# A change to a kernel

A Trainium2 kernel in raw Bass. Each change is traced through the code before it is run; then its result is given, and at the end why.

## The inputs

From the reference program:

~~~python
kernel_name = 'mk_conv_seq_d4_conv_nchw256_r2_b2a622'
~~~

The reference program's inputs, by name, type and shape:

~~~text
x: float32 [4, 128, 32, 32]
L0_conv_Wq: float32 [32, 128]
L0_conv_Wk: float32 [32, 128]
L0_conv_Wv: float32 [32, 128]
L0_conv_Wp: float32 [128, 32]
L1_conv_w1: float32 [32, 128]
L1_conv_bn1_g: float32 [32]
L1_conv_bn1_b: float32 [32]
L1_conv_bn1_m: float32 [32]
L1_conv_bn1_v: float32 [32]
L1_conv_woff: float32 [27, 32, 3, 3]
L1_conv_boff: float32 [27]
L1_conv_w2: float32 [32, 32, 3, 3]
L1_conv_dcn_b: float32 [32]
L1_conv_bn2_g: float32 [32]
L1_conv_bn2_b: float32 [32]
L1_conv_bn2_m: float32 [32]
L1_conv_bn2_v: float32 [32]
L1_conv_w3: float32 [128, 32]
L1_conv_bn3_g: float32 [128]
L1_conv_bn3_b: float32 [128]
L1_conv_bn3_m: float32 [128]
L1_conv_bn3_v: float32 [128]
L2_conv_wq: float32 [16, 128]
L2_conv_bq: float32 [16]
L2_conv_wk: float32 [16, 128]
L2_conv_bk: float32 [16]
L2_conv_wv: float32 [128, 128]
L2_conv_bv: float32 [128]
L2_conv_gamma: float32 [1, 128, 1, 1]
L3_conv_gn_w: float32 [128]
L3_conv_gn_b: float32 [128]
L3_conv_Wq: float32 [128, 128]
L3_conv_bq: float32 [128]
L3_conv_Wk: float32 [128, 128]
L3_conv_bk: float32 [128]
L3_conv_Wv: float32 [128, 128]
L3_conv_bv: float32 [128]
L3_conv_Wp: float32 [128, 128]
L3_conv_bp: float32 [128]
~~~

## The kernel

This version passes the check below. Parts that the changes do not touch are left out, as marked.

~~~python
import numpy as np
import concourse.bass as bass
from concourse import mybir
from contextlib import ExitStack
BATCH, C, H, W = 4, 128, 32, 32
N = H * W
P = 128
TILES = N // P
ROWS = P // W
HALF = 512
R = 32
QK2 = C // 8
TAPS = 9
CORNERS = 4
# ... lines 15 to 21 left out
OFFS = 3 * TAPS
TAPS_A_TURN = 3
TURNS = TAPS // TAPS_A_TURN
TR = TAPS_A_TURN * R
# ... lines 26 to 43 left out
def build(nc, x_dram, weights_dram, out_dram):
    fp32, fp32r, bf16, int32 = mybir.dt.float32, mybir.dt.float32r, mybir.dt.bfloat16, mybir.dt.int32
    ALU, ACT, X = mybir.AluOpType, mybir.ActivationFunctionType, mybir.AxisListType.X
# ... lines 47 to 49 left out
    with ctx:
# ... lines 51 to 56 left out
        def wt(name, rows=P):
            a, b = AT[name]
            return wts[0:rows, a:b]
        ident = wt("ident")
        xall = sb("xall", [P, BATCH, N])
        x3 = sb("x3", [P, N])
        h3 = sb("h3", [P, N])
        o3T = h3[:, :].rearrange("p (t c) -> p t c", c=C)
        q_stack = [sb(f"q_stack{n}", [P, N], fp32r) for n in range(2)]
        k_stack = [sb(f"k_stack{n}", [P, N], fp32r) for n in range(2)]
# ... lines 67 to 70 left out
        vT = sb("vT", [P, TILES, C + 1])
        expT = sb("expT", [P, TILES, N])
        inv0 = sb("inv0", [P, TILES])
        inv = sb("inv", [P, TILES])
        oT = sb("oT", [P, TILES, C])
        bn_std = sb("bn_std", [P, 3])
        bn_s = sb("bn_s", [P, 3])
# ... lines 78 to 83 left out
        probsT = sb("probsT", [P, N])
        at = 0
# ... lines 86 to 97 left out
        h2 = sb("h2", [P, HALF // 2])
        x2_sum = oT[:, :, :].rearrange("p t c -> p (t c)")
# ... lines 100 to 107 left out
        q3 = offs4 = sb("q3_offs4", [P, N])
        k3 = sb("k3", [P, N])
        v3T = sb("v3T", [P, TILES, C])
        u3 = sb("u3", [P, C])
# ... lines 112 to 114 left out
        neg_max3 = sb("neg_max3", [P, TILES])
        denom3 = sb("denom3", [P, TILES])
        inv3 = sb("inv3", [P, TILES])
        probs = sb("probs", [P, 2, N])
# ... lines 119 to 123 left out
        pa, pq, pc, pd = pb("pa"), pb("pq"), pb("pc"), pb("pd")
        a0, a1 = pa[:, 0:HALF], pa[:, HALF:N]
        b0, b1 = pq[:, 0:HALF], pq[:, HALF:N]
        c0, c1 = pc[:, 0:HALF], pc[:, HALF:N]
        d0, d1 = pd[:, 0:HALF], pd[:, HALF:N]
# ... lines 129 to 131 left out
        x_in = [sem(f"x_in{b}") for b in range(BATCH)]
# ... lines 133 to 148 left out
        off_mm, off_read, mask_exp = sem("off_mm"), sem("off_read"), sem("mask_exp")
# ... lines 150 to 157 left out
        w2_mm, h2_ready, w3_mm = sem("w2_mm"), sem("h2_ready"), sem("w3_mm")
        x2_added, x2_ready = sem("x2_added"), sem("x2_ready")
        qk2_mm = sem("qk2_mm")
        k2_high, k2_ready = sem("k2_high"), sem("k2_ready")
        q2_high, q2_ready = sem("q2_high"), sem("q2_ready")
        k2_copied = sem("k2_copied")
        v2_mm, v2_ready = sem("v2_mm"), sem("v2_ready")
        s2_mm, max2_done = sem("s2_mm"), sem("max2_done")
        shift2_ready, shift2_mm, shift2_done = sem("shift2_ready"), sem("shift2_mm"), sem("shift2_done")
        t2_mm, exp2_done = sem("t2_mm"), sem("exp2_done")
        o2_mm, o2_norm, tr2_mm = sem("o2_mm"), sem("o2_norm"), sem("tr2_mm")
        x3_base = sem("x3_base")
        mom_ready, g_mm = sem("mom_ready"), sem("g_mm")
        gvar_ready, gstd_ready, h3_ready = sem("gvar_ready"), sem("gstd_ready"), sem("h3_ready")
        k3_mm, k3_ready = sem("k3_mm"), sem("k3_ready")
        q3_mm, q3_ready = sem("q3_mm"), sem("q3_ready")
        v3_mm, v3_ready = sem("v3_mm"), sem("v3_ready")
        s3_mm, max3_done, exp3_done = sem("s3_mm"), sem("max3_done"), sem("exp3_done")
        inv3_done, pt_mm, pt_copied = sem("inv3_done"), sem("pt_mm"), sem("pt_copied")
        o3_mm, o3_norm, tr3_mm = sem("o3_mm"), sem("o3_norm"), sem("tr3_mm")
        x3s_ready = sem("x3s_ready")
        y_ready, y_out = sem("y_ready"), sem("y_out")
        block = ctx.enter_context(nc.Block())
        def half(h):
            return slice(h * HALF, (h + 1) * HALF)
        def tile(t):
            return slice(t * P, (t + 1) * P)
        def quarter(c, n=1):
            return slice(c * R, (c + n) * R)
        def s0_pair(b, t):
            return pa if b else (pa, pc)[t % 2]
        def shift0_bank(b, h):
            return (a0, a1)[h] if b else d0
        def v0_bank(b):
            return (c1 if b else d1)[:, 0:TILES * R]
        def e0_bank(j):
            return (b0, b1)[j % 2]
        def o0_bank(b, h):
            return c0 if b else (c0, c1)[h]
# ... lines 197 to 201 left out
            return outs_before(b) + (h + 1) * (2 if b else 1)
        def p0_bank(b, i):
            return c1 if b else (pd, pq)[i][:, :]
        def tr0_bank(b, i):
# ... lines 206 to 220 stand in the diff
            sp.dma_start(wts[:, FIRST:WIDTH], weights_dram[:, FIRST:WIDTH]).then_inc(weights_in, 16)
            for b in range(2, BATCH):
                sp.dma_start(xall[:, b, :], x_view[b]).then_inc(x_in[b], 16)
            for b in range(BATCH):
# ... lines 225 to 230 left out
            for b in range(BATCH):
                for h in range(2):
                    sp.wait_ge(y_ready, 2 * b + h + 1)
                    sp.dma_start(out_view[b, :, half(h)], y[:, half(h)]).then_inc(y_out, 16)
            sp.wait_ge(y_out, 32 * BATCH)
            for n in range(2):
                sp.wait_ge(tab_out[n], 32 * (BATCH // 2))
        @block.gpsimd
        def _(pool):
            for b in range(BATCH):
                pool.wait_ge(rows_ready, b + 1)
                pool.wait_ge(tab_out[b % 2], 32 * (b // 2) + 32)
                for t in range(TILES):
                    if b:
                        pool.wait_ge(slot_free, TILES * (b - 1) + t + 1)
                    for k in range(TAPS):
                        at = t * TAPS + k
                        nc.gpsimd.indirect_dma_start(
                            got[:, t, k, :], None, tables[b % 2],
                            bass.IndirectOffsetOnAxis(ap=rows_all[:, b, at:at + 1], axis=0)).then_inc(got_sem[t], 16)
        @block.tensor
        def _(pe):
            def l0_qk(b, h):
# ... lines 254 to 256 left out
                elif h == 0:
# ... lines 258 to 261 left out
                nc.tensor.matmul(pa[:, half(h)], wt("wqk0"), xall[:, b, half(h)], start=True, stop=True).then_inc(qk0_mm, 1)
            def l0_v(b):
# ... lines 264 to 272 left out
                for j in range(TILES):
                    last = nc.tensor.matmul(v0_bank(b)[:, j * R:(j + 1) * R], xall[:, b, tile(j)], wt("wv0"),
                                            start=True, stop=True)
                last.then_inc(v0_mm, 1)
            def scores(t, stack, pair, done):
                for h in range(2):
                    last = nc.tensor.matmul(pair[:, half(h)], q_stack[stack][0:3 * R, tile(t)],
                                            k_stack[stack][0:3 * R, half(h)], start=True, stop=True)
                last.then_inc(done, 1)
# ... lines 282 to 290 left out
            def shift_rows(h, bank, done):
                for t in range(4 * h, 4 * h + 4):
                    last = nc.tensor.matmul(bank[3 * R:4 * R, (t - 4 * h) * P:(t - 4 * h + 1) * P], shift[:, t, :],
                                            ident16[:, :], start=True, stop=True)
                last.then_inc(done, 1)
# ... lines 296 to 302 left out
            def shifted_scores(h, j, stack, bank, done):
                nc.tensor.matmul(bank, k_stack[stack][:, tile(j)], q_stack[stack][:, half(h)], start=True, stop=True)\
                    .then_inc(done, 1)
# ... lines 306 to 314 left out
            def l0_values(b, h, g):
# ... lines 316 to 323 left out
                for n in range(2):
                    j = 2 * g + n
                    last = nc.tensor.matmul(o0_bank(b, h)[2 * R * n:2 * R * (n + 1), :], vT0[:, j, :], expT[:, j, half(h)],
                                            start=g == 0, stop=g == TILES // 2 - 1)
                if g == TILES // 2 - 1:
                    last.then_inc(o0_mm, 1)
            def l0_out(b, i):
                tiles = out_tiles(b, i)
                pe.wait_ge(o4_copied, 2 * b + tiles[0] // 4 + 1)
                if b:
                    pe.wait_ge(x1_ready, outs_before(b) + i)
                    pe.wait_ge(v0_ready, min(b + 2, BATCH))
                    pe.wait_ge(tab_copied, 3 * b)
                for n, t in enumerate(tiles):
                    last = nc.tensor.matmul(p0_bank(b, i)[:, 2 * n * P:2 * n * P + P + 1], o4[:, tile(t)], wt("wp0"),
                                            start=True, stop=True)
                last.then_inc(p0_mm, 1)
            def l0_turn(b, i):
                pe.wait_ge(n0_done, outs_before(b) + i + 1)
                for n, t in enumerate(out_tiles(b, i)):
                    last = nc.tensor.transpose(tr0_bank(b, i)[:, tile(n)], on4[:, t, :], ident)
                last.then_inc(tr0_mm, 1)
            def l1_conv1(b, h):
# ... lines 347 to 349 left out
                if b and h == 0:
                    pe.wait_ge(off_read, b)
                if b and h:
                    pe.wait_ge(cells_done, 2 * CORNERS * b + CORNERS)
                nc.tensor.matmul(conv1_bank(b, h), wt("w1"), xall[:, b, half(h)], start=True, stop=True).then_inc(conv1_mm, 1)
            def l1_table(b, n):
                if n == 0:
                    pe.wait_ge(cells_done, 2 * CORNERS * b + 2 * CORNERS)
                    pe.wait_ge(v0_ready, min(b + 2, BATCH) if b else 1)
                if b or n:
                    pe.wait_ge(tab_copied, 3 * b + n)
                for k in PIECES[n]:
                    last = nc.tensor.transpose(c1[:, k % 4 * P:(k % 4 + 1) * P], strided[:, k, :], ident)
                last.then_inc(tab_mm, 1)
            def l1_offsets(b, h):
# ... lines 365 to 367 left out
                for n, (oy, ox) in enumerate(PLACES):
                    last = nc.tensor.matmul(conv1_bank(b, h)[quarter(n), :], wt("woff")[:, quarter(n)],
                                            cells[:, h * H // 2 + oy:(h + 1) * H // 2 + oy, ox:ox + W],
                                            start=True, stop=True)
                last.then_inc(off4_mm, 1)
            def l1_offsets_turn(b):
                pe.wait_ge(off4_copied, 2 * b + 2)
                for t in range(TILES):
                    last = nc.tensor.matmul(d0[:, t * OFFS:(t + 1) * OFFS], offs4[:, tile(t)], wt("osum"),
                                            start=True, stop=True)
                last.then_inc(off_mm, 1)
            def l1_turn(b, t):
# ... lines 380 to 382 left out
                if b and t == 0:
                    pe.wait_ge(h2_ready, b)
                if b or t:
                    pe.wait_ge(st_copied, TILES * b + t)
                for g in range(TURNS):
                    last = nc.tensor.transpose(d1[0:TR, g * P:(g + 1) * P], samples[:, t % 2, g * TR:(g + 1) * TR], ident)
# ... lines 389 to 394 stand in the diff
                                                samplesT[:, g, c * N // 4:(c + 1) * N // 4],
                                                start=g == 0, stop=g == TURNS - 1)
                last.then_inc(w2_mm, 1)
            def l1_conv3(b):
                pe.wait_ge(h2_ready, b + 1)
# ... lines 400 to 469 stand in the diff
                nc.tensor.matmul(c1[:, 0:C], wt("wvT3"), wt("wp3"), start=True, stop=True)
                nc.tensor.matmul(c1[:, C:C + 1], wt("wp3"), wt("bv3"), start=True, stop=True).then_inc(setup_pe, 1)
            def l3_groups(b):
                pe.wait_ge(mom_ready, b + 1)
# ... lines 474 to 520 stand in the diff
                    l0_qk(0, h)
                l0_v(0)
                for t in range(6):
                    l0_scores(0, t)
# ... lines 525 to 634 left out
            def between():
                b = BATCH - 1
# ... lines 637 to 644 left out
                for t in range(4, TILES):
                    l1_turn(0, t)
            def second_begin(b):
                for h in range(2):
# ... lines 649 to 655 stand in the diff
                for j in range(TILES):
                    l2_shifted(b, 0, j)
                    if j == 1:
                        l2_scores(b, 6)
# ... lines 660 to 678 left out
                l2_values(b, 7)
                l2_turn(b, 1)
                l3_groups(b)
                for h in range(2):
# ... lines 683 to 698 stand in the diff
                        second_begin(b + 1)
                    l3_values(b, t)
                    if more and t == 5:
# ... lines 702 to 705 left out
            for b in range(1, BATCH):
# ... lines 707 to 711 left out
            for b in range(BATCH):
                second_step(b)
        @block.scalar
        def _(act):
            def copy(to, bank):
                return nc.scalar.activation(to, bank, ACT.Copy)
            def load_table(function, n):
                nc.scalar.activation(table_load[:, n:n + 1], wt("ones"), function)
            def l0_qk(b, h):
# ... lines 721 to 723 left out
                nc.scalar.activation(q_stack[b % 2][0:2 * R, half(h)], pa[0:2 * R, half(h)], ACT.Copy, scale=float(R) ** -0.5)\
                    .then_inc(q0_high, 1)
                copy(k_stack[b % 2][quarter(0), half(h)], pa[quarter(3), half(h)])
                copy(k_stack[b % 2][quarter(2), half(h)], pa[quarter(2), half(h)]).then_inc(k0_high, 1)
            def l0_v(b):
# ... lines 729 to 731 left out
                copy(vT0[:, :, 0:R], v0_bank(b).rearrange("p (j r) -> p j r", r=R)).then_inc(v0_ready, 1)
            def l0_shift(b, h):
                act.wait_ge(shift0_mm, 2 * b + h + 1)
                copy(q_stack[b % 2][quarter(3), half(h)], shift0_bank(b, h)[quarter(3), :]).then_inc(shift0_done, 1)
            def l0_exp(b, h, j):
# ... lines 737 to 739 left out
                nc.scalar.activation(expT[:, j, half(h)], e0_bank(j), ACT.Exp).then_inc(exp0_done, 1)
            def l0_values(b, h):
# ... lines 742 to 744 left out
                copy(o4[:, half(h)], o0_bank(b, h)).then_inc(o4_copied, 1)
            def l1_cells(b, h):
# ... lines 747 to 749 left out
                for c in range(CORNERS):
                    dy, dx = c // 2, c % 2
                    at = slice(1 - dy + h * H // 2, 1 - dy + (h + 1) * H // 2)
                    nc.scalar.activation(cells[quarter(c), at, 1 - dx:1 - dx + W],
                                         conv1_bank(b, h)[quarter(c), :].rearrange("p (a b) -> p a b", b=W), ACT.Relu,
                                         bias=bn_t[quarter(c), 0:1], scale=bn_s[quarter(c), 0:1]).then_inc(cells_done, 1)
            def l1_table(b, n):
# ... lines 757 to 760 left out
                copy(tabS[:, b % 2, first:first + chunks, :],
                     c1[:, 0:chunks * P].rearrange("p (k d) -> p k d", d=P)).then_inc(tab_copied, 1)
            def l1_offsets(b, h):
                act.wait_ge(off4_mm, 2 * b + h + 1)
                nc.scalar.activation(offs4[:, half(h)], conv1_bank(b, h), ACT.Identity, bias=wt("boff"))\
                    .then_inc(off4_copied, 1)
            def l1_mask(b):
                act.wait_ge(off_read, b + 1)
                nc.scalar.activation(mexp[:, :, :], offs[:, :, YX:OFFS], ACT.Exp, scale=-1.0).then_inc(mask_exp, 1)
            def l1_turn(b, t):
                act.wait_ge(st_mm, TILES * b + t + 1)
                copy(samplesT[:, :, tile(t)], d1[0:TR, 0:TURNS * P].rearrange("p (g n) -> p g n", g=TURNS))\
                    .then_inc(st_copied, 1)
            def l1_conv2(b):
                act.wait_ge(w2_mm, b + 1)
                nc.scalar.activation(h2[:, :], d1[:, 0:N // 4], ACT.Relu, bias=bn_t[:, 1:2], scale=bn_s[:, 1:2])\
                    .then_inc(h2_ready, 1)
            def l1_end(b, h):
                act.wait_ge(x2_added, 2 * b + h + 1)
                nc.scalar.activation(xall[:, b, half(h)], x2_sum[:, half(h)], ACT.Relu, bias=bn_t[:, 2:3])\
                    .then_inc(x2_ready, 1)
# ... lines 782 to 794 stand in the diff
                    act.wait_ge(h3_ready, 2 * b)
# ... lines 796 to 802 stand in the diff
                        act.wait_ge(o0_mm, 2 * BATCH)
# ... lines 804 to 810 stand in the diff
            def l3_deviation(b):
                act.wait_ge(gvar_ready, b + 1)
                nc.scalar.activation(gstd[:, :], gvar[:, :], ACT.Sqrt).then_inc(gstd_ready, 1)
            def l3_residual(b):
                act.wait_ge(mom_ready, b + 1)
                if b:
                    act.wait_ge(y_out, 32 * b)
                nc.scalar.activation(y[:, :], x3[:, :], ACT.Identity, bias=bp3s[:, :], scale=2.0 ** -0.5)\
# ... lines 819 to 843 stand in the diff
                l0_v(0)
                l0_shift(0, 0)
                for j in range(TILES):
# ... lines 847 to 867 left out
            def first_step(b):
                more, before = b + 1 < BATCH, b >= 2
# ... lines 870 to 913 left out
            def between():
                b = BATCH - 1
# ... lines 916 to 926 left out
                l1_turn(0, 7)
            def second_begin(b):
                for h in range(2):
# ... lines 930 to 936 stand in the diff
                    l2_exp(b, 0, j)
                l2_shift(b, 1)
                for j in range(TILES):
# ... lines 940 to 946 left out
                load_table(ACT.Exp, 2 * b + 1)
                l3_residual(b)
                for h in range(2):
                    l3_k(b, h)
                for h in range(2):
                    l3_v(b, h)
                l3_exp(b, 0)
                l3_exp(b, 1)
# ... lines 955 to 961 stand in the diff
                        l3_exp(b, t + 2)
                    if more and t == 5:
                        l1_conv2(b + 1)
                    if more and t == 6:
                        for h in range(2):
                            l1_end(b + 1, h)
                    if more and t == 7:
                        second_begin(b + 1)
                l3_values(b, TILES - 1)
            for h in range(2):
                act.dma_start(xall[:, 0, half(h)], x_view[0, :, half(h)]).then_inc(x0_in[h], 16)
            act.dma_start(xall[:, 1, :], x_view[1]).then_inc(x_in[1], 16)
            act.wait_ge(setup_dve, 1)
            nc.scalar.activation(bn_std[:, :], bn_std[:, :], ACT.Sqrt).then_inc(setup_sqrt, 1)
            load_table(ACT.Exp, 2 * BATCH)
# ... lines 977 to 979 left out
            for b in range(1, BATCH):
# ... lines 981 to 986 left out
            for b in range(BATCH):
                second_step(b)
        @block.vector
        def _(dve):
            def low_part(stack, c, bank, at, h, before, op, done):
                nc.vector.scalar_tensor_tensor(stack[quarter(c), half(h)], bank[quarter(at), half(h)], before,
                                               stack[quarter(at), half(h)].bitcast(fp32), op, ALU.subtract)\
                    .then_inc(done, 1)
            def maximum(t, pair, done):
                nc.vector.tensor_reduce(neg_max[:, t:t + 1], pair[:, :], axis=X, op=ALU.max, negate=True)\
                    .then_inc(done, 1)
# ... lines 998 to 1004 left out
            def l0_qk(b, h):
                dve.wait_ge(q0_high, 2 * b + h + 1)
                low_part(q_stack[b % 2], 2, pa, 1, h, float(R) ** -0.5, ALU.mult, q0_ready)
# ... lines 1008 to 1012 left out
            def l0_norm(b, i):
# ... lines 1014 to 1016 left out
                bank = p0_bank(b, i).rearrange("p (t c) -> p t c", c=2 * P)
# ... lines 1018 to 1022 left out
            def l0_add(b, i):
# ... lines 1024 to 1026 left out
                nc.vector.tensor_tensor(own, tr0_bank(b, i), own, ALU.add).then_inc(x1_ready, 1)
            def l1_rows(b):
                dve.wait_ge(off_mm, b + 1)
                nc.vector.tensor_copy(offs[:, :, :], d0[:, 0:TILES * OFFS].rearrange("p (t k) -> p t k", k=OFFS))\
                    .then_inc(off_read, 1)
# ... lines 1032 to 1036 left out
                nc.vector.tensor_scalar(low[:, :, :], yx[:, :, :], 0.5, ROUND, ALU.add, ALU.add)
# ... lines 1038 to 1040 left out
                nc.vector.scalar_tensor_tensor(rows_all[:, b, :].rearrange("p (t k) -> p t k", k=TAPS),
                                               low[:, :, 0:TAPS], float(CELLS), low[:, :, TAPS:YX],
                                               ALU.mult, ALU.add).then_inc(rows_ready, 1)
            def l1_corners(b):
                nc.vector.scalar_tensor_tensor(frac[:, :, :], yx[:, :, :], 1.0, low[:, :, :], ALU.add, ALU.subtract)
                dve.drain()
                nc.vector.tensor_scalar(rest[:, :, :], frac[:, :, :], -1.0, 1.0, ALU.mult, ALU.add)
                dve.wait_ge(mask_exp, b + 1)
                nc.vector.tensor_scalar(mask[:, :, :], mexp[:, :, :], 1.0, None, ALU.add)
# ... lines 1050 to 1052 left out
                for dy, part in enumerate((rest, frac)):
                    nc.vector.tensor_tensor(wy[:, dy, :, :], part[:, :, 0:TAPS], mask[:, :, :], ALU.mult)
                dve.drain()
                to = corner_w[:, b, :, :].rearrange("p t (k c) -> p t k c", c=CORNERS)
                for c in range(CORNERS):
                    nc.vector.tensor_tensor(to[:, :, :, c], wy[:, c // 2, :, :], (rest, frac)[c % 2][:, :, TAPS:YX], ALU.mult)
                dve.drain()
            def l1_weigh(b, t):
                dve.wait_ge(got_sem[t], 16 * TAPS * (b + 1))
                nc.vector.tensor_tensor(weighed[:, :, :].rearrange("p k (c r) -> p (k c) r", r=R),
                                        got[:, t, :, :].rearrange("p k (c r) -> p (k c) r", r=R),
                                        corner_w[:, b, t, :].rearrange("p (k a) -> p k a", a=1)
                                        .to_broadcast([P, TAPS * CORNERS, R]), ALU.mult).then_inc(slot_free, 1)
# ... lines 1066 to 1068 left out
            def l1_add(b, t):
                if TILES * b + t >= 2:
                    dve.wait_ge(st_mm, TILES * b + t - 1)
                nc.vector.tensor_tensor(weighed[:, :, 0:2 * R], weighed[:, :, 0:2 * R], weighed[:, :, 2 * R:4 * R], ALU.add)
                dve.drain()
                nc.vector.tensor_tensor(samples[:, t % 2, :].rearrange("p (k r) -> p k r", r=R), weighed[:, :, 0:R],
                                        weighed[:, :, R:2 * R], ALU.add).then_inc(sample_ready, 1)
                dve.drain()
            def l1_samples(b, t):
                l1_weigh(b, t)
# ... lines 1079 to 1097 stand in the diff
            def l2_end(b, h):
# ... lines 1099 to 1105 stand in the diff
                nc.vector.tensor_tensor(gbv2[:, :], wt("bv2"), wt("gamma"), ALU.mult)
                nc.vector.tensor_scalar(bq3s[:, :], wt("bq3"), float(C) ** -0.5, None, ALU.mult)
                dve.wait_ge(setup_act, 1)
                nc.vector.tensor_scalar(bp3s[:, :], c1[:, C:C + 1], wt("bp3"), 2.0 ** -0.5, ALU.add, ALU.mult)\
                    .then_inc(setup_act, 1)
            def l3_moments(b):
# ... lines 1112 to 1114 left out
                nc.vector.scalar_tensor_tensor(mom[:, 1:2], mom[:, 0:1], mom[:, 0:1], mom[:, 1:2], ALU.mult, ALU.add)\
                    .then_inc(mom_ready, 1)
            def l3_variance(b):
                dve.wait_ge(g_mm, b + 1)
                nc.vector.tensor_copy(gmom[:, :], b1[:, 0:2])
                dve.drain()
                nc.vector.tensor_scalar(gsq[:, :], gmom[:, 0:1], gmom[:, 0:1], EPS, ALU.mult, ALU.subtract)
                dve.drain()
                nc.vector.tensor_tensor(gvar[:, :], gmom[:, 1:2], gsq[:, :], ALU.subtract).then_inc(gvar_ready, 1)
            def l3_norm(b):
# ... lines 1125 to 1127 left out
                nc.vector.tensor_tensor(gscale[:, :], gscale[:, :], wt("gn_w"), ALU.mult)
                dve.drain()
                nc.vector.tensor_tensor(gbias[:, :], gmom[:, 0:1], gscale[:, :], ALU.mult)
                dve.drain()
                nc.vector.tensor_tensor(gbias[:, :], wt("gn_b"), gbias[:, :], ALU.subtract)
                dve.drain()
                for h in range(2):
                    nc.vector.tensor_scalar(h3[:, half(h)], x3[:, half(h)], gscale[:, :], gbias[:, :], ALU.mult, ALU.add)\
                        .then_inc(h3_ready, 1)
            def l3_q(b, h):
                dve.wait_ge(q3_mm, 2 * b + h + 1)
                nc.vector.tensor_scalar(q3[:, half(h)], pa[:, half(h)], float(C) ** -0.5, bq3s[:, :], ALU.mult, ALU.add)\
# ... lines 1140 to 1146 stand in the diff
                nc.vector.reciprocal(inv3[:, t:t + 1], denom3[:, t:t + 1]).then_inc(inv3_done, 1)
            def l3_end(b, h):
# ... lines 1149 to 1155 stand in the diff
                    l0_qk(0, h)
                for t in range(4):
                    l0_max(0, t)
                shift_parts(0, shift0_ready)
# ... lines 1160 to 1177 left out
            def first_step(b):
                more, before = b + 1 < BATCH, b >= 2
# ... lines 1180 to 1210 left out
            def between():
# ... lines 1212 to 1218 left out
                l1_corners(BATCH - 1)
# ... lines 1220 to 1224 left out
            def second_step(b):
                more = b + 1 < BATCH
# ... lines 1227 to 1252 left out
                l2_end(b, 1)
                l3_moments(b)
                l3_variance(b)
                l3_norm(b)
                for h in range(2):
                    l3_q(b, h)
                l3_max(b, 0)
                l3_max(b, 1)
                for t in range(TILES):
                    l3_inverse(b, t)
                    if more and t < 5:
                        l1_weigh(b + 1, t + 3)
                    if t + 2 < TILES:
                        l3_max(b, t + 2)
                    if more and t < 5:
                        l1_add(b + 1, t + 3)
                    if more and t == 6:
                        for h in range(2):
                            l1_end(b + 1, h)
                    if more and t == 7:
                        second_begin(b + 1)
# ... lines 1274 to 1278 left out
            nc.vector.memset(vT[:, :, C:C + 1], 1.0)
            dve.wait_ge(weights0_in, 16)
            nc.vector.tensor_scalar(bn_std[:, :], wt("bn_v"), EPS, None, ALU.add).then_inc(setup_dve, 1)
            nc.vector.tensor_copy(ident16[:, :], ident)
            for n in range(2):
                nc.vector.tensor_copy(k_stack[n][quarter(3), :], wt("ones")[quarter(3), :].to_broadcast([R, N]))
            dve.wait_ge(setup_sqrt, 1)
            nc.vector.reciprocal(bn_s[:, :], bn_std[:, :])
            dve.drain()
            nc.vector.tensor_tensor(bn_s[:, :], bn_s[:, :], wt("bn_g"), ALU.mult)
            dve.drain()
            nc.vector.tensor_tensor(bn_t[:, :], wt("bn_m"), bn_s[:, :], ALU.mult)
            dve.drain()
            nc.vector.tensor_tensor(bn_t[:, :], wt("bn_b"), bn_t[:, :], ALU.subtract)
            dve.drain()
            nc.vector.scalar_tensor_tensor(bn_t[:, 1:2], bn_s[:, 1:2], wt("dcn_b"), bn_t[:, 1:2], ALU.mult,
                                           ALU.add).then_inc(setup_dve, 1)
            first_image()
            for b in range(1, BATCH):
# ... lines 1298 to 1302 left out
            for b in range(BATCH):
                second_step(b)
def pack(a):
# ... lines 1306 to 1329 left out
    to = np.zeros((CORNERS, R, 4, R), np.float32)
# ... lines 1331 to 1374 left out
~~~

## The check

Each version is built for the chip and then run in the instruction-level simulator with its race detector on. The run must end, and the outputs must be finite and agree with the reference within bounds. A version can fail by a data race, a semaphore race, a deadlock, NaN or inf, wrong values, a read of memory that it has not written, or a refusal by the build. The simulator fills memory that was never written with NaN and refuses most reads of bytes that still belong to an earlier tile.

## Change 1, to the kernel above

~~~diff
--- before.py
+++ after.py
@@ -206,15 +206,42 @@
             return c1[:, 0:2 * P] if b else (c0, c1)[i]
         def conv1_bank(b, h):
             return d0 if b else (d0, d1)[h]
-        def s2_pair(b, t):
-            return (pa, pc)[t % 2] if b else pa
-        def e2_bank(h, j):
-            return (b0, b1)[j % 2] if h == 0 else (b0, b1, a0)[j % 3]
-        def e_free(h, j):
+        LAST = BATCH - 1
+        def w3_banks(b):
+            return pc if b else pa
+        def v2_bank(b, h):
+            return b1 if b else (c0, c1)[h]
+        def s2_pair(b):
+            return pc if b else pa
+        def shift2_bank(b, h):
+            if b == 0:
+                return (b1, c1)[h]
+            return c1 if b == LAST and h else d1
+        def e2_bank(b, h, j):
+            if b == 0:
+                return (b0, b1)[j % 2] if h == 0 else (b0, b1, a0)[j % 3]
+            return (b1, d1)[j % 2] if b == LAST else b1
+        def e_free(b, h, j):
+            if b:
+                return max(TILES * h + j - (b == LAST), 0)
             return {(0, 0): 0, (0, 1): 0, (1, 0): TILES - 1, (1, 1): TILES, (1, 2): 0}.get(
                 (h, j), TILES * h + j + 1 - (2, 3)[h])
-        def o2_bank(t):
-            return (a1, c0, d0)[t % 3][:, 0:C + 1]
+        def o2_bank(b, t):
+            return ((c0, c1)[t % 2] if b else (a1, c0, d0)[t % 3])[:, 0:C + 1]
+        def tr2_bank(b, h):
+            return (b1, c0)[h] if b else (c1, b0)[h]
+        def k3_banks(b):
+            return pc if b == LAST else pa
+        def v3_bank(b, h):
+            return (b0, b1)[h] if b == LAST else b0
+        def s3_pair(b, t):
+            return (pa, pc)[t % 2] if b == LAST else pa
+        def pt_bank(b, g):
+            return (b0, b1)[g] if b == LAST else b0
+        def o3_bank(b, t):
+            return ((d0, d1)[t % 2] if b == LAST else d0)[:, 0:C]
+        def tr3_bank(b, h):
+            return (b0, b1)[h] if b == LAST else b0
         @block.sync
         def _(sp):
             sp.dma_start(wts[:, 0:FIRST], weights_dram[:, 0:FIRST]).then_inc(weights0_in, 16)
@@ -389,6 +416,8 @@
                 last.then_inc(st_mm, 1)
             def l1_conv2(b):
                 pe.wait_ge(st_copied, TILES * b + TILES)
+                if b >= 2:
+                    pe.wait_ge(shift2_done, 2 * b)
                 for g in range(TURNS):
                     for c in range(4):
                         last = nc.tensor.matmul(d1[quarter(c), 0:N // 4], wt("w2", TR)[:, g * R:(g + 1) * R],
@@ -400,70 +429,79 @@
                 if b == 0:
                     pe.wait_ge(shift0_done, 2 * BATCH)
                 else:
-                    pe.wait_ge(exp3_done, TILES * b - 1)
+                    pe.wait_ge(mom_ready, b)
                 for c in (0, 2, 1, 3):
                     if c == 1:
                         pe.wait_ge(w3_mm, 4 * b + 2)
-                    nc.tensor.matmul(pa[:, c * N // 4:(c + 1) * N // 4], wt("w3")[quarter(c), :], h2[quarter(c), :],
+                    nc.tensor.matmul(w3_banks(b)[:, c * N // 4:(c + 1) * N // 4], wt("w3")[quarter(c), :], h2[quarter(c), :],
                                      start=True, stop=True).then_inc(w3_mm, 1)
             def l2_qk(b, h):
                 pe.wait_ge(x2_ready, 2 * b + h + 1)
-                nc.tensor.matmul(pa[:, half(h)], wt("wqk2"), xall[:, b, half(h)], start=True, stop=True).then_inc(qk2_mm, 1)
-            def l2_v(b):
+                nc.tensor.matmul(s2_pair(b)[:, half(h)], wt("wqk2"), xall[:, b, half(h)], start=True, stop=True).then_inc(qk2_mm, 1)
+            def l2_v(b, h):
                 pe.wait_ge(x2_ready, 2 * b + 2)
                 if b == 0:
                     pe.wait_ge(tab_copied, 3 * BATCH)
                     pe.wait_ge(o4_copied, 2 * BATCH)
+                elif h:
+                    pe.wait_ge(v2_ready, 2 * b + 1)
                 else:
-                    pe.wait_ge(exp3_done, TILES * b)
-                for j in range(TILES):
-                    last = nc.tensor.matmul(pc[:, tile(j)], xall[:, b, tile(j)], wt("wv2"), start=True, stop=True)
+                    pe.wait_ge(gvar_ready, b)
+                for j in range(4):
+                    last = nc.tensor.matmul(v2_bank(b, h)[:, tile(j)], xall[:, b, tile(4 * h + j)], wt("wv2"),
+                                            start=True, stop=True)
                 last.then_inc(v2_mm, 1)
             def l2_scores(b, t):
                 if t == 0:
                     pe.wait_ge(k2_ready, 2 * b + 2)
                     pe.wait_ge(k2_copied, 2 * b + 2)
                     pe.wait_ge(q2_ready, 2 * b + 2)
-                if b == 0 and t:
-                    pe.wait_ge(max2_done, t)
-                if b and t == 1:
-                    pe.wait_ge(v2_ready, b + 1)
-                if b and t >= 2:
-                    pe.wait_ge(max2_done, TILES * b + t - 1)
-                scores(t, 0, s2_pair(b, t), s2_mm)
+                else:
+                    pe.wait_ge(max2_done, TILES * b + t)
+                scores(t, 0, s2_pair(b), s2_mm)
             def l2_shift(b, h):
-                if h == 0 and b:
-                    pe.wait_ge(y_ready, 2 * b)
                 pe.wait_ge(shift2_ready, 2 * b + h + 1)
                 if h:
                     pe.wait_ge(max2_done, TILES * b + TILES)
-                    pe.wait_ge(v2_ready, b + 1)
-                shift_rows(h, (b1, c1)[h], shift2_mm)
+                    pe.wait_ge(v2_ready, 2 * b + 2)
+                    pe.wait_ge(shift2_done, 2 * b + 1)
+                elif b:
+                    pe.wait_ge(h2_ready, b + 1)
+                shift_rows(h, shift2_bank(b, h), shift2_mm)
             def l2_shifted(b, h, j):
                 if j == 0:
                     pe.wait_ge(shift2_done, 2 * b + h + 1)
-                if e_free(h, j):
-                    pe.wait_ge(exp2_done, 2 * TILES * b + e_free(h, j))
-                shifted_scores(h, j, 0, e2_bank(h, j), t2_mm)
+                    pe.wait_ge(v2_ready, 2 * b + 2)
+                if e_free(b, h, j):
+                    pe.wait_ge(exp2_done, 2 * TILES * b + e_free(b, h, j))
+                shifted_scores(h, j, 0, e2_bank(b, h, j), t2_mm)
             def l2_values(b, t):
                 if t % 4 == 0:
                     pe.wait_ge(exp2_done, 2 * TILES * b + TILES * (t // 4 + 1))
-                if t >= 3:
-                    pe.wait_ge(o2_norm, TILES * b + t - 2)
-                if t == 1 and b == 0:
-                    pe.wait_ge(v2_ready, 1)
-                if t == 2 and b == 0:
-                    pe.wait_ge(off_read, BATCH)
+                if t == 0:
+                    pe.wait_ge(v2_ready, 2 * b + 2)
+                if b == 0:
+                    if t >= 3:
+                        pe.wait_ge(o2_norm, t - 2)
+                    if t == 2:
+                        pe.wait_ge(off_read, BATCH)
+                else:
+                    if t == 0:
+                        pe.wait_ge(max2_done, TILES * b + TILES)
+                    if t == 1:
+                        pe.wait_ge(shift2_done, 2 * b + 1 + (b == LAST))
+                    if t >= 2:
+                        pe.wait_ge(o2_norm, TILES * b + t - 1)
                 for j in range(TILES):
-                    last = nc.tensor.matmul(o2_bank(t), expT[:, j, tile(t)], vT[:, j, :], start=j == 0, stop=j == TILES - 1)
+                    last = nc.tensor.matmul(o2_bank(b, t), expT[:, j, tile(t)], vT[:, j, :], start=j == 0, stop=j == TILES - 1)
                 last.then_inc(o2_mm, 1)
             def l2_turn(b, h):
                 pe.wait_ge(o2_norm, TILES * b + 4 * h + 4)
                 if h == 0:
                     pe.wait_ge(shift2_done, 2 * b + 2)
-                bank = (c1, b0)[h]
+                    pe.wait_ge(exp2_done, 2 * TILES * (b + 1))
                 for t in range(4):
-                    last = nc.tensor.transpose(bank[:, tile(t)], oT[:, 4 * h + t, :], ident)
+                    last = nc.tensor.transpose(tr2_bank(b, h)[:, tile(t)], oT[:, 4 * h + t, :], ident)
                 last.then_inc(tr2_mm, 1)
             def l3_weights():
                 pe.wait_ge(tab_copied, 3)
@@ -474,47 +512,65 @@
                 nc.tensor.matmul(b1[:, 0:2], wt("gavg"), mom[:, :], start=True, stop=True).then_inc(g_mm, 1)
             def l3_k(b, h):
                 pe.wait_ge(h3_ready, 2 * b + h + 1)
-                nc.tensor.matmul(pc[:, half(h)], wt("wk3"), h3[:, half(h)], start=True, stop=True).then_inc(k3_mm, 1)
+                if b and b < LAST:
+                    pe.wait_ge(exp3_done, TILES * b)
+                nc.tensor.matmul(k3_banks(b)[:, half(h)], wt("wk3"), h3[:, half(h)], start=True, stop=True).then_inc(k3_mm, 1)
             def l3_q(b, h):
                 pe.wait_ge(h3_ready, 2 * b + h + 1)
+                if b < LAST:
+                    pe.wait_ge(k3_ready, 2 * b + h + 1)
+                else:
+                    pe.wait_ge(exp3_done, TILES * b)
                 nc.tensor.matmul(pa[:, half(h)], wt("wq3"), h3[:, half(h)], start=True, stop=True).then_inc(q3_mm, 1)
             def l3_v(b, h):
-                pe.wait_ge(h3_ready, 2 * b + h + 1)
-                for j in range(4 * h, 4 * h + 4):
-                    last = nc.tensor.matmul(pq[:, tile(j)], h3[:, tile(j)], u3[:, :], start=True, stop=True)
+                pe.wait_ge(h3_ready, 2 * b + 2)
+                if b < LAST and h:
+                    pe.wait_ge(v3_ready, 2 * b + 1)
+                elif b:
+                    pe.wait_ge(y_ready, 2 * b)
+                for j in range(4):
+                    last = nc.tensor.matmul(v3_bank(b, h)[:, tile(j)], h3[:, tile(4 * h + j)], u3[:, :], start=True, stop=True)
                 last.then_inc(v3_mm, 1)
             def l3_scores(b, t):
                 if t == 0:
                     pe.wait_ge(q3_ready, 2 * b + 2)
                     pe.wait_ge(k3_ready, 2 * b + 2)
-                if t >= 2:
+                elif b < LAST:
+                    pe.wait_ge(exp3_done, TILES * b + t)
+                elif t >= 2:
                     pe.wait_ge(exp3_done, TILES * b + t - 1)
-                pair = (pa, pc)[t % 2]
-                for h in range(2):
-                    last = nc.tensor.matmul(pair[:, half(h)], q3[:, tile(t)], k3[:, half(h)], start=True, stop=True)
+                for h in range(2):
+                    last = nc.tensor.matmul(s3_pair(b, t)[:, half(h)], q3[:, tile(t)], k3[:, half(h)], start=True, stop=True)
                 last.then_inc(s3_mm, 1)
-            def l3_turn(b, t):
+            def l3_turn(b, t, g):
                 pe.wait_ge(exp3_done, TILES * b + t + 1)
+                copies = 2 * (TILES * b + t) + g - (b == LAST)
                 if t == 0:
                     pe.wait_ge(v3_ready, 2 * b + 2)
-                else:
-                    pe.wait_ge(pt_copied, TILES * b + t)
-                for j in range(TILES):
-                    last = nc.tensor.transpose(pq[:, tile(j)], probs[:, t % 2, tile(j)], ident)
+                if t or (g and b < LAST):
+                    pe.wait_ge(pt_copied, copies)
+                for j in range(4):
+                    last = nc.tensor.transpose(pt_bank(b, g)[:, tile(j)], probs[:, t % 2, tile(4 * g + j)], ident)
                 last.then_inc(pt_mm, 1)
             def l3_values(b, t):
-                pe.wait_ge(pt_copied, TILES * b + t + 1)
-                if t:
+                pe.wait_ge(pt_copied, 2 * (TILES * b + t) + 2)
+                if b < LAST and t:
                     pe.wait_ge(o3_norm, TILES * b + t)
+                elif b == LAST:
+                    if t >= 2:
+                        pe.wait_ge(o3_norm, TILES * b + t - 1)
+                    elif t:
+                        pe.wait_ge(exp2_done, 2 * TILES * BATCH)
                 for j in range(TILES):
-                    last = nc.tensor.matmul(d0[:, 0:C], probsT[:, tile(j)], v3T[:, j, :], start=j == 0, stop=j == TILES - 1)
+                    last = nc.tensor.matmul(o3_bank(b, t), probsT[:, tile(j)], v3T[:, j, :], start=j == 0, stop=j == TILES - 1)
                 last.then_inc(o3_mm, 1)
             def l3_end(b, h):
                 pe.wait_ge(o3_norm, TILES * b + 4 * h + 4)
-                pe.wait_ge(pt_copied, TILES * b + TILES)
-                bank = (b0, b1)[h]
+                pe.wait_ge(pt_copied, 2 * TILES * (b + 1))
+                if b < LAST and h:
+                    pe.wait_ge(y_ready, 2 * b + 1)
                 for t in range(4):
-                    last = nc.tensor.transpose(bank[:, tile(t)], o3T[:, 4 * h + t, :], ident)
+                    last = nc.tensor.transpose(tr3_bank(b, h)[:, tile(t)], o3T[:, 4 * h + t, :], ident)
                 last.then_inc(tr3_mm, 1)
             def first_image():
                 for h in range(2):
@@ -649,7 +705,8 @@
                     l2_qk(b, h)
             def second_step(b):
                 more = b + 1 < BATCH
-                l2_v(b)
+                for h in range(2):
+                    l2_v(b, h)
                 for t in range(6):
                     l2_scores(b, t)
                 l2_shift(b, 0)
@@ -683,16 +740,16 @@
                     l3_k(b, h)
                 for h in range(2):
                     l3_q(b, h)
-                l3_v(b, 0)
+                for h in range(2):
+                    l3_v(b, h)
                 l3_scores(b, 0)
-                l3_v(b, 1)
-                l3_scores(b, 1)
                 for t in range(TILES):
-                    l3_turn(b, t)
+                    for g in range(2):
+                        l3_turn(b, t, g)
                     if more and 1 <= t < 6:
                         l1_turn(b + 1, t + 2)
-                    if t + 2 < TILES:
-                        l3_scores(b, t + 2)
+                    if t + 1 < TILES:
+                        l3_scores(b, t + 1)
                     if more and t == 6:
                         l1_conv3(b + 1)
                     if more and t == 7:
@@ -782,13 +839,13 @@
             def l2_qk(b, h):
                 act.wait_ge(qk2_mm, 2 * b + h + 1)
                 for to, at in ((q_stack[0], slice(0, 2 * R)), (k_stack[0], quarter(2))):
-                    nc.scalar.activation(to[at, half(h)], pa[at, half(h)], ACT.Identity, bias=wt("bqk2")[at, :])\
+                    nc.scalar.activation(to[at, half(h)], s2_pair(b)[at, half(h)], ACT.Identity, bias=wt("bqk2")[at, :])\
                         .then_inc(k2_high if to is k_stack[0] else q2_high, 1)
-                nc.scalar.activation(k_stack[0][quarter(0), half(h)], pa[quarter(3), half(h)], ACT.Identity,
+                nc.scalar.activation(k_stack[0][quarter(0), half(h)], s2_pair(b)[quarter(3), half(h)], ACT.Identity,
                                      bias=wt("bqk2")[quarter(3), :]).then_inc(k2_copied, 1)
-            def l2_v(b):
-                act.wait_ge(v2_mm, b + 1)
-                copy(vT[:, :, 0:C], pc[:, :].rearrange("p (j c) -> p j c", c=C)).then_inc(v2_ready, 1)
+            def l2_v(b, h):
+                act.wait_ge(v2_mm, 2 * b + h + 1)
+                copy(vT[:, 4 * h:4 * h + 4, 0:C], v2_bank(b, h).rearrange("p (j c) -> p j c", c=C)).then_inc(v2_ready, 1)
             def l2_base(b):
                 act.wait_ge(x2_ready, 2 * b + 2)
                 if b:
@@ -796,7 +853,7 @@
                 nc.scalar.activation(x3[:, :], xall[:, b, :], ACT.Identity, bias=gbv2[:, :]).then_inc(x3_base, 1)
             def l2_shift(b, h):
                 act.wait_ge(shift2_mm, 2 * b + h + 1)
-                copy(q_stack[0][quarter(3), half(h)], (b1, c1)[h][quarter(3), :]).then_inc(shift2_done, 1)
+                copy(q_stack[0][quarter(3), half(h)], shift2_bank(b, h)[quarter(3), :]).then_inc(shift2_done, 1)
             def l2_exp(b, h, j):
                 if j == 0:
                     if b == 0:
@@ -804,7 +861,7 @@
                     else:
                         act.wait_ge(o2_mm, TILES * (b - 1) + 4 * h + 4)
                 act.wait_ge(t2_mm, 2 * TILES * b + TILES * h + j + 1)
-                nc.scalar.activation(expT[:, j, half(h)], e2_bank(h, j), ACT.Exp).then_inc(exp2_done, 1)
+                nc.scalar.activation(expT[:, j, half(h)], e2_bank(b, h, j), ACT.Exp).then_inc(exp2_done, 1)
             def l3_weights():
                 act.wait_ge(setup_pe, 1)
                 copy(u3[:, :], c1[:, 0:C]).then_inc(setup_act, 1)
@@ -819,25 +876,25 @@
                     .then_inc(x3s_ready, 1)
             def l3_k(b, h):
                 act.wait_ge(k3_mm, 2 * b + h + 1)
-                nc.scalar.activation(k3[:, half(h)], pc[:, half(h)], ACT.Identity, bias=wt("bk3")).then_inc(k3_ready, 1)
+                nc.scalar.activation(k3[:, half(h)], k3_banks(b)[:, half(h)], ACT.Identity, bias=wt("bk3")).then_inc(k3_ready, 1)
             def l3_v(b, h):
                 act.wait_ge(v3_mm, 2 * b + h + 1)
-                copy(v3T[:, 4 * h:4 * h + 4, :], pq[:, half(h)].rearrange("p (j c) -> p j c", c=C)).then_inc(v3_ready, 1)
+                copy(v3T[:, 4 * h:4 * h + 4, :], v3_bank(b, h).rearrange("p (j c) -> p j c", c=C)).then_inc(v3_ready, 1)
             def l3_exp(b, t):
                 act.wait_ge(max3_done, TILES * b + t + 1)
                 if t >= 2:
-                    act.wait_ge(pt_mm, TILES * b + t - 1)
-                nc.scalar.activation(probs[:, t % 2, :], (pa, pc)[t % 2][:, :], ACT.Exp, bias=neg_max3[:, t:t + 1],
+                    act.wait_ge(pt_mm, 2 * (TILES * b + t - 1))
+                nc.scalar.activation(probs[:, t % 2, :], s3_pair(b, t)[:, :], ACT.Exp, bias=neg_max3[:, t:t + 1],
                                      accum_out=denom3[:, t:t + 1]).then_inc(exp3_done, 1)
-            def l3_turn(b, t):
-                act.wait_ge(pt_mm, TILES * b + t + 1)
-                if t:
+            def l3_turn(b, t, g):
+                act.wait_ge(pt_mm, 2 * (TILES * b + t) + g + 1)
+                if t and g == 0:
                     act.wait_ge(o3_mm, TILES * b + t)
-                copy(probsT[:, :], pq[:, :]).then_inc(pt_copied, 1)
+                copy(probsT[:, half(g)], pt_bank(b, g)).then_inc(pt_copied, 1)
             def l3_values(b, t):
                 act.wait_ge(o3_mm, TILES * b + t + 1)
                 act.wait_ge(inv3_done, TILES * b + t + 1)
-                nc.scalar.activation(o3T[:, t, :], d0[:, 0:C], ACT.Copy, scale=inv3[:, t:t + 1]).then_inc(o3_norm, 1)
+                nc.scalar.activation(o3T[:, t, :], o3_bank(b, t), ACT.Copy, scale=inv3[:, t:t + 1]).then_inc(o3_norm, 1)
             def first_image():
                 for h in range(2):
                     l0_qk(0, h)
@@ -930,7 +987,8 @@
                     l2_qk(b, h)
             def second_step(b):
                 more = b + 1 < BATCH
-                l2_v(b)
+                for h in range(2):
+                    l2_v(b, h)
                 l2_base(b)
                 l2_shift(b, 0)
                 for j in range(TILES):
@@ -955,7 +1013,8 @@
                 for t in range(TILES):
                     if t:
                         l3_values(b, t - 1)
-                    l3_turn(b, t)
+                    for g in range(2):
+                        l3_turn(b, t, g)
                     if more and 1 <= t < 6:
                         l1_turn(b + 1, t + 2)
                     if t + 2 < TILES:
@@ -1079,19 +1138,19 @@
                 l1_add(b, t)
             def l1_end(b, h):
                 dve.wait_ge(w3_mm, 4 * b + 3 + h)
-                nc.vector.scalar_tensor_tensor(x2_sum[:, half(h)], pa[:, half(h)], bn_s[:, 2:3], xall[:, b, half(h)],
+                nc.vector.scalar_tensor_tensor(x2_sum[:, half(h)], w3_banks(b)[:, half(h)], bn_s[:, 2:3], xall[:, b, half(h)],
                                                ALU.mult, ALU.add).then_inc(x2_added, 1)
             def l2_qk(b, h):
                 dve.wait_ge(q2_high, 2 * b + h + 1)
-                low_part(q_stack[0], 2, pa, 1, h, wt("bqk2")[quarter(1), :], ALU.add, q2_ready)
+                low_part(q_stack[0], 2, s2_pair(b), 1, h, wt("bqk2")[quarter(1), :], ALU.add, q2_ready)
                 dve.wait_ge(k2_high, 2 * b + h + 1)
-                low_part(k_stack[0], 1, pa, 2, h, wt("bqk2")[quarter(2), :], ALU.add, k2_ready)
+                low_part(k_stack[0], 1, s2_pair(b), 2, h, wt("bqk2")[quarter(2), :], ALU.add, k2_ready)
             def l2_max(b, t):
                 dve.wait_ge(s2_mm, TILES * b + t + 1)
-                maximum(t, s2_pair(b, t), max2_done)
+                maximum(t, s2_pair(b), max2_done)
             def l2_values(b, t):
                 dve.wait_ge(o2_mm, TILES * b + t + 1)
-                bank = o2_bank(t)
+                bank = o2_bank(b, t)
                 nc.vector.reciprocal(inv[:, t:t + 1], bank[:, C:C + 1])
                 dve.drain()
                 nc.vector.tensor_scalar(oT[:, t, :], bank[:, 0:C], inv[:, t:t + 1], None, ALU.mult).then_inc(o2_norm, 1)
@@ -1099,7 +1158,7 @@
                 if h == 0:
                     dve.wait_ge(x3_base, b + 1)
                 dve.wait_ge(tr2_mm, 2 * b + h + 1)
-                nc.vector.scalar_tensor_tensor(x3[:, half(h)], (c1, b0)[h], wt("gamma"), x3[:, half(h)], ALU.mult, ALU.add)
+                nc.vector.scalar_tensor_tensor(x3[:, half(h)], tr2_bank(b, h), wt("gamma"), x3[:, half(h)], ALU.mult, ALU.add)
                 dve.drain()
                 nc.vector.bn_stats(stats[:, h, :], x3[:, half(h)])
             def l3_weights():
@@ -1140,7 +1199,7 @@
                     .then_inc(q3_ready, 1)
             def l3_max(b, t):
                 dve.wait_ge(s3_mm, TILES * b + t + 1)
-                nc.vector.tensor_reduce(neg_max3[:, t:t + 1], (pa, pc)[t % 2][:, :], axis=X, op=ALU.max, negate=True)\
+                nc.vector.tensor_reduce(neg_max3[:, t:t + 1], s3_pair(b, t)[:, :], axis=X, op=ALU.max, negate=True)\
                     .then_inc(max3_done, 1)
             def l3_inverse(b, t):
                 dve.wait_ge(exp3_done, TILES * b + t + 1)
@@ -1149,7 +1208,7 @@
                 if h == 0:
                     dve.wait_ge(x3s_ready, b + 1)
                 dve.wait_ge(tr3_mm, 2 * b + h + 1)
-                nc.vector.scalar_tensor_tensor(y[:, half(h)], (b0, b1)[h], 2.0 ** -0.5, y[:, half(h)], ALU.mult, ALU.add)\
+                nc.vector.scalar_tensor_tensor(y[:, half(h)], tr3_bank(b, h), 2.0 ** -0.5, y[:, half(h)], ALU.mult, ALU.add)\
                     .then_inc(y_ready, 1)
             def first_image():
                 for h in range(2):
~~~

### Trace

1. The diff in order:
   - Bank helpers: `w3_banks`, `v2_bank`, `s2_pair(b)`, `shift2_bank`, `e2_bank(b,..)`, `e_free(b,..)`, `o2_bank(b,..)`, `tr2_bank`, `k3_banks`, `v3_bank`, `s3_pair`, `pt_bank`, `o3_bank`, `tr3_bank`. They reassign PSUM per image.
   - PE `l1_conv2`: a `shift2_done` wait for b >= 2, bank d1.
   - PE `l1_conv3`, `l2_qk`, `l2_v`, `l2_scores`, `l2_shift`, `l2_shifted`, `l2_values`, `l2_turn`: new banks and waits. `v2_mm` and `v2_ready` now count two per image.
   - PE `l3_k`, `l3_q`, `l3_v`, `l3_scores`, `l3_turn(b,t,g)`, `l3_values`, `l3_end`: new banks or waits. `pt_mm` and `pt_copied` count two per tile.
   - PE `second_step`: `l2_v` and `l3_v` are looped over h. Only `l3_scores(b, 0)` comes before the tile loop, and the loop issues `l3_scores(b, t + 1)`.
   - ACT and DVE bodies follow the new banks and counts. The ACT tile loop runs `l3_turn` for g = 0, 1.

2. Does conv3 for the next image meet a live pc? For b = 1, `pe.wait_ge(mom_ready, b)` waits for image 0's moments. On DVE these come after `l2_end(0, 1)`, which has read the transposes. Image 0 then runs layer 3 in pa, b0 and d0, so pc is idle. `l2_qk(1,h)` waits for `x2_ready` 2+h+1, which follows the `x2_added` read of that pc half. This closes.

3. Do d1's users collide? For b = 1, `l2_shift` writes d1 at `bank[3 * R:4 * R, ...]`, partitions 96 to 127. `l1_turn(2, t)` writes `d1[0:TR, ...]`, partitions 0 to 95. These are different quadrants, and the Trainium skill's PSUM page says that different quadrants of one bank may be accessed together. `l1_conv2(2)` writes all four quarters and waits for `shift2_done` >= 4, which is both shifts of images 0 and 1. `l2_shift(b, 0)` waits for `h2_ready` b+1, so conv2's result has been read. This closes.

4. Layer 2 of the middle and last images:
   - Middle image: `e_free(1,0,3)` = 3 and `e_free(1,1,0)` = 8, so every earlier exp is done before the single bank b1 is reused.
   - Last image: `e_free(3,0,2)` = 1, the exp that used b1 two places earlier; `e_free(3,1,0)` = 7, which is j = 6 on b1. Both are right.
   - `l2_values`, t = 2, b = 1 waits for `o2_norm` 8+1, the norm of tile 0 on c0.
   - `l2_v(b,0)` in b1 waits for `gvar_ready` b, so `l3_variance` has read b1. `l2_v(b,1)` waits for `v2_ready` 2b+1, given by ACT's `l2_v(b,0)`.
   These close.

5. Layer 2 of image 0: `v2_bank` is c0 and c1. `l2_shift(0,1)` on c1 waits for `v2_ready` 2, and `l2_values` t = 0 waits for the same before c0 is used at t = 1. `l2_scores(0,t)` waits for `max2_done` t on the one pair pa. `l2_turn(0,0)` on c1 waits for `shift2_done` 2 and `exp2_done` 16. No conflict appears in the printed lines.

6. Layer 3 of image 0, up to the scores: `l3_k(0,h)` writes pa; ACT reads it and raises `k3_ready`. `l3_q(0,h)` waits for `k3_ready` h+1 and then reuses the same half. `l3_v(0,0)` writes b0, and `l3_v(0,1)` waits for `v3_ready` 1. ACT runs `l3_k` twice, then `l3_v` twice, so `v3_ready` 1 is given without needing anything later on PE. `l3_scores(0,0)` waits for `q3_ready` 2 and `k3_ready` 2, which DVE and ACT give. `s3_mm` becomes 1.

7. Does the split turn fit the ACT order? PE now issues, at t = 0:
   - `l3_turn(0,0,0)`: waits for `exp3_done` >= 1 and `v3_ready` >= 2, then `pt_mm` = 1;
   - `l3_turn(0,0,1)`: `copies = 2 * (TILES * b + t) + g - (b == LAST)` = 1, and `if t or (g and b < LAST)` holds, so it waits for `pt_copied` >= 1;
   - only then `l3_scores(b, t + 1)`, which is `l3_scores(0,1)`.
   The increment of `pt_copied` to 1 comes from ACT's `l3_turn(0,0,0)`.

8. What precedes that on ACT? The unchanged lines before the loop are `l3_exp(b, 0)` and `l3_exp(b, 1)`; the loop `for t in range(TILES):` follows. The hunk at ACT's loop changes only the `l3_turn` call. So ACT must pass `l3_exp(0,1)` first, whose line is `act.wait_ge(max3_done, TILES * b + t + 1)`, that is `max3_done` >= 2.
   `max3_done` reaches 2 only through DVE's `l3_max(0,1)`, which waits for `s3_mm` >= 2. `s3_mm` reaches 2 only through PE's `l3_scores(0,1)`, which is behind the `pt_copied` wait of step 7.

9. Is there another source that breaks the circle? `pt_copied` is incremented only in ACT's `l3_turn`. `s3_mm` is incremented only in PE's `l3_scores`, once per call. Could ACT start the copy ahead of `l3_exp(0,1)`? The Trainium skill's PSUM page states that the ScalarE queue is strict FIFO, and the wait stands in ACT's own stream, so it cannot. Could PE pull `l3_scores(0,1)` ahead? The skill's TensorE page says MATMULs stay in program order and only LDWEIGHTS is pulled forward; moreover the wait blocks the stream. The PE lines between `l3_scores(b, 0)` and the loop are all shown in the diff, with no second scores call.
   The circle is: PE at `pt_copied` >= 1, ACT at `max3_done` >= 2, DVE at `s3_mm` >= 2. The old code avoided it by issuing `l3_scores(b, 1)` before the loop with two banks pairs; the new code issues one ahead too few for ACT's order.

10. Would the last image do the same? With b = 3, `l3_turn(3,0,1)` needs no `pt_copied` wait, since `g and b < LAST` is false and t = 0. PE goes on to `l3_scores(3,1)`, so that image is not blocked at t = 0. The stop happens long before, at b = 0.

11. Remaining layer 3 counts. For b = LAST, `l3_turn` t = 1, g = 0 waits for 2·25+0−1 = 49 copies, the copy of (t = 0, g = 0) being number 49; right. `l3_exp` at t = 2 waits for `pt_mm` 2(8b+1), both turns of tile 0; right. `l3_end` with h = 1 waits for `y_ready` 2b+1 for the shared b0; right.

12. Weighing. The circle in steps 7 to 9 depends on no timing: it is met on every schedule, in the first image's layer 3. It precedes conv2 and conv3 of image 1 and the new sharing of pc and of d1's quarters, and no earlier race was found in image 0's printed layer 2 lines. The run is expected to stop with PE, ACT and DVE waiting on each other.

Verdict before the run: it deadlocks (chance of passing: 3 in 100).

### Result

The version deadlocked.

~~~text
DeadlockException: Deadlock detected!
simulate(): machine quiescent with 47 timeline(s) still parked — deadlock:
  core 0 I-2021: parked on SemWait { wait: SyncWait { sync_type: semaphore, id: 200, ant_name: Some("pt_copied"), wait_mode: sem_ge_imm, wait_value: Some(1), wait_reg: None }, receive_overhead_ns: 29 }
  core 0 I-4058: parked on SemWait { wait: SyncWait { sync_type: semaphore, id: 196, ant_name: Some("max3_done"), wait_mode: sem_ge_imm, wait_value: Some(2), wait_reg: None }, receive_overhead_ns: 8 }
[cut]
~~~

## Trying a fix

Steps 7 to 9 found it: the printed waits, `pt_copied` >= 1 and `max3_done` >= 2, are PE and ACT in that circle; DVE's wait is in the cut part. `l3_scores` must again lead by two; moving only ACT's `l3_exp` would leave DVE's `l3_max(b, 1)`-first order.

~~~diff
--- before.py
+++ after.py
@@ -744,4 +744,5 @@
                     l3_v(b, h)
                 l3_scores(b, 0)
+                l3_scores(b, 1)
                 for t in range(TILES):
                     for g in range(2):
@@ -749,6 +750,6 @@
                     if more and 1 <= t < 6:
                         l1_turn(b + 1, t + 2)
-                    if t + 1 < TILES:
-                        l3_scores(b, t + 1)
+                    if t + 2 < TILES:
+                        l3_scores(b, t + 2)
                     if more and t == 6:
                         l1_conv3(b + 1)
~~~

`l3_scores(b, 1)` needs only `exp3_done` 8b+1, given before ACT's second exp; later `l3_scores(b, t + 2)` needs the exp of t+1, which precedes ACT's turn t. The single pair pa stays guarded, and DVE's `l3_max(b, t + 2)` before `l1_add` again suits `l1_turn`. The risk is a second circle in layer 2 of images 1 and 2, where the single bank b1 tightens the exp waits and much of the interleaving is left out. Chance of passing: 66 in 100.

The patched version passed the check.

The passing run confirms the cure in the simulator; it was not run on a chip. `l3_scores(b, 1)` does not always need `exp3_done`: in the last image `elif t >= 2` leaves it out, and there `l3_scores(b, t + 2)` waits only for the exp of t, not of t+1. "must again lead by two" is too strong; by the printed lines ACT and DVE could be paced one ahead together. The `l1_turn` remark guesses at left-out waits. The change's one-ahead score order is given up, its banks kept.

## Why change 1 failed

Rule, from the code: a wait is met only if its increment can be issued without passing that same wait. The original kernel issued two scores before its loop, which protected ACT's `l3_exp(b, 1)`. The changed kernel would hang on a chip as well: the Trainium skill's page on debugging hangs lists unsatisfiable semaphore waits as a cause, and this circle needs no timing.

The trace in hindsight. Steps 7 to 9 decided it. Recounted and holding: `e_free(3,1,0)` is 8 - 1 = 7 in step 4, the wait for 49 copies in step 11, and TR = 96 in step 3, so `l1_turn` and `l2_shift` take different quadrants of d1. Step 2's list of image 0's layer 3 banks leaves out b1, which `l3_groups` writes; what it concludes about pc does not depend on that. Step 9 names the old order's two bank pairs as well; the patched version shows that the lead of two scores suffices, with images 0 to 2 on pa alone. Step 12's place for image 1's conv2 on PE rests partly on left-out lines. The first run did not reach the bank sharing in later images; the patched version keeps those bank lines and passed.

To carry over. When a change issues fewer tiles ahead on one engine, or adds a wait there on another engine's increment, check that the other engines' in-order streams do not ask for a tile further ahead before giving an increment that the first engine waits for.
